# A change to a kernel

A Trainium2 kernel in Tile for eight cores. Each change is traced through the code before it is run; then its result is given, and at the end why.

## The inputs

From the reference program:

~~~python
kernel_name = 'mk_xattn_ffn_d2_seqx_r4_aa91db'
~~~

The reference program's inputs, by name, type and shape, before any split over the cores:

~~~text
x: bfloat16 [4, 512, 256]
ctx_1024: bfloat16 [4, 1024, 256]
L0_xattn_cos: bfloat16 [1024, 32]
L0_xattn_sin: bfloat16 [1024, 32]
L0_xattn_ln_lat_g: bfloat16 [256]
L0_xattn_ln_lat_b: bfloat16 [256]
L0_xattn_ln_ctx_g: bfloat16 [256]
L0_xattn_ln_ctx_b: bfloat16 [256]
L0_xattn_Wq: bfloat16 [256, 1024]
L0_xattn_Wkv: bfloat16 [256, 2048]
L0_xattn_Wo: bfloat16 [1024, 256]
L0_xattn_bo: bfloat16 [256]
L0_ffn_router_w: bfloat16 [8, 256]
L0_ffn_router_b: bfloat16 [8]
L0_ffn_expert_w: bfloat16 [8, 256, 256]
L0_ffn_expert_b: bfloat16 [8, 256]
L1_xattn_Wq: bfloat16 [256, 16, 64]
L1_xattn_bq: bfloat16 [16, 64]
L1_xattn_Wk: bfloat16 [256, 16, 64]
L1_xattn_bk: bfloat16 [16, 64]
L1_xattn_Wv: bfloat16 [256, 16, 64]
L1_xattn_bv: bfloat16 [16, 64]
L1_xattn_Wo: bfloat16 [16, 64, 256]
L1_xattn_bo: bfloat16 [256]
L1_ffn_Wq: bfloat16 [256, 512]
L1_ffn_Wk: bfloat16 [256, 512]
L1_ffn_Ws: bfloat16 [256, 40]
L1_ffn_Wd: bfloat16 [256, 40]
L1_ffn_Wv: bfloat16 [5, 256, 64]
L1_ffn_Wo: bfloat16 [5, 64, 256]
~~~

## The kernel

This version passes the check below. Parts that the changes do not touch are left out, as marked.

~~~python
import concourse.bass as bass
import concourse.tile as tile
from concourse import mybir
from concourse import replica_groups as RG
from concourse.masks import make_identity
BF = mybir.dt.bfloat16
F32 = mybir.dt.float32
U32 = mybir.dt.uint32
AF = mybir.ActivationFunctionType
ALU = mybir.AluOpType
AX = mybir.AxisListType
POOL = mybir.EngineType.Pool
EPS = 1e-5
# ... lines 14 to 33 left out
def kernel(tc, ins, outs):
    nc = tc.nc
    ins = {k: v[:] for k, v in ins.items()}
    PE, ACT, DVE, PL, SP = nc.tensor, nc.scalar, nc.vector, nc.gpsimd, nc.sync
    import contextlib
    from collections import deque
    I32 = mybir.dt.int32
    with contextlib.ExitStack() as es:
        W = es.enter_context(tc.sbuf_pool(name="w", bufs=1))
        R = es.enter_context(tc.sbuf_pool(name="r", bufs=3))
        ps = es.enter_context(tc.psum_pool(name="ps", bufs=2))
        es.enter_context(tc.manual_schedule())
        def wt(name, shape, dt=BF, tag=None):
            return W.tile(shape, dt, name=name, tag=tag or name, bufs=1)
        def pm(name, tag):
            return ps.tile([128, 512], F32, name=name, tag=tag, bufs=1)
        def pmb(name, tag):
            return ps.tile([128, 1024], BF, name=name, tag=tag, bufs=1)
        ctx = wt("ctx", [128, 4, 256])
        SP.dma_start(out=ctx[:], in_=ins["ctx_1024"][0].rearrange("(n p) d -> p n d", p=128))
        xin = wt("xin", [128, 2, 256])
        wkv0 = wt("wkv0", [128, 2, 2048], tag="A")
# ... lines 56 to 58 left out
        vrow, flat, r0 = {}, {}, 0
        for nm in ("L0_xattn_ln_ctx_g", "L0_xattn_ln_ctx_b", "L0_xattn_ln_lat_g", "L0_xattn_ln_lat_b", "L1_xattn_bq", "L1_xattn_bk", "L1_xattn_bv"):
            src = ins[nm]
# ... lines 62 to 75 left out
        SP.dma_start(out=cs[:, :, 2, :], in_=ins["L0_xattn_cos"].rearrange("(n p) d -> p n d", p=128))
        SP.dma_start(out=cs[:, :, 1, :], in_=ins["L0_xattn_sin"].rearrange("(n p) d -> p n d", p=128))
# ... lines 78 to 82 left out
        SP.dma_start(out=wkv0[:, :, 1024:1536], in_=kvsrc[:, :, 1024:1536])
        SP.dma_start(out=wkv0[:, :, 512:1024], in_=kvsrc[:, :, 512:1024])
        SP.dma_start(out=wq0[:, :, 512:1024], in_=q0src[:, :, 512:1024])
        SP.dma_start(out=wkv0[:, :, 1536:2048], in_=kvsrc[:, :, 1536:2048])
# ... lines 87 to 91 left out
        wv1 = load_w("wv1", ins["L1_xattn_Wv"].rearrange("d h k -> d (h k)"), 1024)
        ew = wt("ew", [128, 8, 2, 256], tag="B")
        SP.dma_start(out=ew[:], in_=ins["L0_ffn_expert_w"].rearrange("e (b p) d -> p e b d", p=128))
        wo0 = wt("wo0", [128, 8, 256])
        SP.dma_start(out=wo0[:], in_=ins["L0_xattn_Wo"].rearrange("(k p) f -> p k f", p=128))
        bo0 = wt("bo0", [1, 256])
        SP.dma_start(out=bo0[:], in_=ins["L0_xattn_bo"].unsqueeze(0))
        for nm in ("L1_xattn_bk", "L1_xattn_bq", "L1_xattn_bv"):
            vload(SP, nm)
        rw = wt("rw", [8, 256])
# ... lines 102 to 109 stand in the diff
        wkf = load_w("wkf", ins["L1_ffn_Wk"], 512)
        wsd = wt("wsd", [128, 2, 80])
        SP.dma_start(out=wsd[:, :, 0:40], in_=ins["L1_ffn_Ws"].rearrange("(k p) f -> p k f", p=128))
        SP.dma_start(out=wsd[:, :, 40:80], in_=ins["L1_ffn_Wd"].rearrange("(k p) f -> p k f", p=128))
# ... lines 114 to 118 left out
        SP.dma_start(out=wof[:, 0:2, :], in_=woflat[0:256, :].rearrange("(n p) f -> p n f", p=128))
        SP.dma_start(out=wof[0:64, 2, :], in_=woflat[256:320, :])
        late = {}
        def late_weights():
            late["wq1"] = a = wt("wq1", [128, 2, 1024], tag="wq")
            SP.dma_start(out=a[:], in_=ins["L1_xattn_Wq"].rearrange("(k p) h f -> p k (h f)", p=128))
            late["wo1"] = b = wt("wo1", [128, 8, 256], tag="wks")
# ... lines 126 to 136 stand in the diff
        PL.iota(iota8[:], pattern=[[1, 8]], base=0, channel_multiplier=0, allow_small_or_imprecise_dtypes=True)
# ... lines 138 to 144 stand in the diff
        k0r = [wt(f"k0r{g}", [128, 2, 512]) for g in range(4)]
        v0o = [wt(f"v0o{g}", [128, 4, 8, 65]) for g in range(2)]
        v0r = [wt(f"v0r{g}", [128, 4, 8, 65]) for g in range(2)]
        k1o = [wt(f"k1o{g}", [128, 2, 512]) for g in range(4)]
        k1r = [wt(f"k1r{g}", [128, 2, 512]) for g in range(4)]
        v1o = [wt(f"v1o{g}", [128, 4, 8, 65]) for g in range(2)]
        v1r = [wt(f"v1r{g}", [128, 4, 8, 65]) for g in range(2)]
        kfo = [wt(f"kfo{g}", [128, 4, 128]) for g in range(2)]
        kfr = [wt(f"kfr{g}", [128, 4, 128]) for g in range(2)]
        vfo = [wt(f"vfo{g}", [128, 8, 65]) for g in range(2)]
        vfr = [wt(f"vfr{g}", [128, 8, 65]) for g in range(2)]
# ... lines 156 to 163 left out
        def send(dst, src):
            s = cc.sems[sem_no[0]]
            sem_no[0] += 1
            for arm in tc.SwitchCoreId([POOL], n=128):
                cc.remote_dma(dst[:], src[:], remote_sem=s, **_route(arm, (arm.logical % 8) ^ 1))
            pending.append((dst, s))
        def recv(dst):
# ... lines 171 to 201 stand in the diff
                PE.transpose(p[:, k * 128:(k + 1) * 128], xn[:, k * 128:(k + 1) * 128], ident[:])
            return p
        def evac2(p):
            t = R.tile([128, 2, 128], BF, name="xnT", tag="xnT")
            DVE.tensor_copy(t[:], p[:, 0:256].rearrange("p (k t) -> p k t", k=2))
# ... lines 207 to 222 stand in the diff
        def swap_halves(hf, e0, e1):
            cols = slice(hf * 512, (hf + 1) * 512)
            for q, eng in ((0, e0), (1, e1)):
                for k in range(2):
# ... lines 227 to 229 left out
        swap_halves(0, ACT.copy, ACT.copy)
        PL.tensor_scalar(out=cs[:, :, 0, :], in0=cs[:, :, 1, :], scalar1=-1.0, scalar2=None, op0=ALU.mult)
        crep = wt("crep", [128, 4, 2, 4, 32])
        PL.tensor_copy(crep[:, :, 0], cs[:, :, 2, :].unsqueeze(2).to_broadcast([128, 4, 4, 32]))
# ... lines 234 to 240 stand in the diff
        DVE.tensor_scalar(out=ctxnT[:, 0, :], in0=pc[:, 0:512], scalar1=vcol("L0_xattn_ln_ctx_g", 0), scalar2=vcol("L0_xattn_ln_ctx_b", 0), op0=ALU.mult, op1=ALU.add)
        ACT.activation(out=ctxnT[:, 1, :], in_=pc[:, 512:1024], func=AF.Identity, scale=vcol("L0_xattn_ln_ctx_g", 1), bias=vcol("L0_xattn_ln_ctx_b", 1))
        ropeT = wt("ropeT", [128, 2, 512])
        pr = ps.tile([128, 2, 1024], BF, name="pr", tag="sc", bufs=2)
        for j in range(2):
            for i in range(4):
# ... lines 247 to 254 stand in the diff
            yield 1.05
            t1 = R.tile([128, 512], BF, name="t1", bufs=2)
# ... lines 257 to 263 stand in the diff
            for _ in g:
# ... lines 265 to 275 stand in the diff
            ln = R.tile([128, 256], BF, name="ln", tag="xn")
            DVE.tensor_scalar(out=ln[:], in0=xin[:, i, :], scalar1=xmv[:, i, 0:1], scalar2=rr[:, i:i + 1], op0=ALU.subtract, op1=ALU.mult)
            for k in range(2):
                PE.transpose(pl_[:, k, i * 128:(i + 1) * 128], ln[:, k * 128:(k + 1) * 128], ident[:])
        for k in range(2):
# ... lines 281 to 292 stand in the diff
                    PE.matmul(p[:, j * 256:(j + 1) * 256], wq0[:, k, pr_ * 128:(pr_ + 1) * 128], latT[:, k, :], start=(k == 0), stop=(k == 1))
            yield 0.53
            ACT.copy(q0[g][:], p[:].rearrange("p (j t) -> p j t", j=2))
        def v_task(dst, rem, lhs, w, off, hh, engs, bank):
            for i in range(4):
                p = pm("pv_", bank())
                for k in range(2):
                    PE.matmul(p[:], lhs[:, k, i * 128:(i + 1) * 128], w[:, k, off + hh * 512:off + (hh + 1) * 512], start=(k == 0), stop=(k == 1))
# ... lines 301 to 307 stand in the diff
                self.gen, self.lane, self.done, self.name = gen, lane, False, name
                tasks[name] = self
                lanes[lane].append(self)
        def step(lane):
            q = lanes[lane]
            while q:
                try:
                    return next(q[0].gen)
                except StopIteration:
                    q[0].done = True
                    q.popleft()
            return None
        def ensure(names):
            for nm in names:
                t = tasks[nm]
                n = 0
                while not t.done:
                    step(t.lane)
                    n += 1
                    assert n < 200, nm
        class Slot:
            def __init__(self, scores, cols, clip, pv, post, needs, needs_pv, rv=()):
                self.scores, self.cols, self.clip, self.pv, self.post = scores, cols, clip, pv, post
                self.needs, self.needs_pv, self.rv = needs, needs_pv, rv
                self.s = self.P = None
        def emit_scores(sl):
            ensure(sl.needs)
            sl.s = ps.tile([128, 2, 512], F32, name="s", tag="sc", bufs=2)
            sl.scores(sl.s)
        def emit_exp(sl):
            sl.P = R.tile([128, 2, 512], BF, name="P", tag="P", bufs=4)
            n = sl.cols
            ACT.activation(out=sl.P[:, :, 0:n], in_=sl.s[:, :, 0:n], func=AF.Exp, scale=0.125)
        def emit_clip(sl):
            if sl.clip:
                DVE.tensor_scalar(out=sl.P[:], in0=sl.P[:], scalar1=CLIP_LO, scalar2=CLIP_HI, op0=ALU.max, op1=ALU.min)
# ... lines 344 to 374 stand in the diff
            banks = {}
            left = {}
            out = []
            for pair, t, g in order:
                left[(pair // 2, t)] = left.get((pair // 2, t), 0) + 1
            for pair, t, g in order:
                def scores(s, pair=pair, t=t, g=g):
                    kt = (kr if g else ko)[pair // 2]
                    if g:
                        recv(kt)
                    for i in range(4):
                        for h in range(2):
                            rows = slice(64 * h, 64 * h + 64)
                            PE.matmul(s[:, h, i * 128:(i + 1) * 128], kt[rows, pair % 2, i * 128:(i + 1) * 128], q(pair, t)[rows], start=True, stop=True)
                def pv(P, pair=pair, t=t, g=g):
# ... lines 390 to 396 stand in the diff
                        recv(vt)
                    left[key] -= 1
                    for i in range(4):
                        for h in range(2):
                            PE.matmul(o[:, 2 * (pair % 2) + h, :], P[:, h, i * 128:(i + 1) * 128], vt[:, i, (pair % 4) * 2 + h, :], start=first and i == 0 and h == 0, stop=(g == 1 and i == 3), skip_group_check=True)
                def post(pair=pair, t=t):
                    key = (pair // 2, t)
                    if left[key] or (L, t, pair // 2) in normed:
                        return
                    normed.add((L, t, pair // 2))
                    o = banks[key]
                    rc = R.tile([128, 4], F32, name="rc")
                    DVE.reciprocal(out=rc[:], in_=o[:, :, 64])
                    DVE.tensor_tensor(out=on[L][t][:, 4 * (pair // 2):4 * (pair // 2) + 4, :], in0=o[:, :, 0:64], in1=rc[:].unsqueeze(2).to_broadcast([128, 4, 64]), op=ALU.mult)
                out.append(Slot(scores, 512, L == 0, pv, post, kneed(pair, t), vneed(pair)))
            return out
        ewT = wt("ewT", [128, 2, 8, 256])
# ... lines 414 to 420 stand in the diff
                            c = (k * 2 + j) * 256 + b * 128
# ... lines 422 to 428 stand in the diff
            DVE.tensor_copy(rwT[:], p[:, 0:16].rearrange("p (k e) -> p k e", k=2))
        def oproj(L, t, wo, bias, resid, tagT, tagO, res):
            oT = R.tile([128, 8, 128], BF, name="oT", tag="oT", bufs=2)
            po = None
            for g in range(4):
                while (L, t, g) not in normed:
                    yield 0.0
                p = pmb("oTp", tagT)
                for j in range(2):
                    pr_ = 2 * g + j
                    PE.transpose(p[:, j * 128:(j + 1) * 128], on[L][t][:, 2 * pr_:2 * pr_ + 2, :].rearrange("p h f -> p (h f)"), ident[:])
                yield 0.14
                DVE.tensor_copy(oT[:, 2 * g:2 * g + 2, :], p[:, 0:256].rearrange("p (k t) -> p k t", k=2))
                if tagO != tagT or g == 3:
                    if po is None:
                        po = pm("po", tagO)
                        PE.matmul(po[:, 0:256], ones[:], bias()[:], start=True, stop=False)
                    for k in (range(2 * g, 2 * g + 2) if tagO != tagT else range(8)):
                        PE.matmul(po[:, 0:256], oT[:, k, :], wo()[:, k, :], start=False, stop=(k == 7))
                    yield 0.3 if tagO != tagT else 1.2
            xo = R.tile([128, 256], F32, name="xo", tag="xres", bufs=4)
            DVE.tensor_tensor(out=xo[:], in0=po[:, 0:256], in1=resid(), op=ALU.add)
            res.append(xo)
        x1, x2, x3 = [[], []], [[], []], [[], []]
# ... lines 453 to 517 stand in the diff
            DVE.tensor_scalar(out=k1o[pr_ // 2][:, pr_ % 2, :], in0=p[:], scalar1=vcol("L1_xattn_bk", pr_), scalar2=None, op0=ALU.add)
            if pr_ % 2 == 1:
# ... lines 520 to 548 stand in the diff
            DVE.tensor_tensor(out=bo1v[:], in0=p[0:1, 0:256], in1=bo1[:], op=ALU.add)
        qf = {}
        mo = [wt(f"mo{t}", [128, 8, 5]) for t in range(2)]
        def top2(l, out, name):
# ... lines 553 to 558 left out
            DVE.tensor_tensor(out=E[:], in0=E[:], in1=tri[:].unsqueeze(1).to_broadcast([128, 8, 5, 5]), op=ALU.mult)
            DVE.tensor_tensor(out=G[:], in0=G[:], in1=E[:], op=ALU.add)
            rk = R.tile([128, 8, 5], F32, name=name + "rk", tag="rk")
            DVE.reduce_sum(out=rk[:], in_=G[:], axis=AX.X)
# ... lines 563 to 581 stand in the diff
            yield 0.95
            gl = R.tile([128, 2, 8, 5], F32, name="gl")
            DVE.tensor_copy(gl[:], pg[:, 0:80].rearrange("p (a h e) -> p a h e", a=2, e=5))
            ACT.copy(kfo[t][:], pk[:].rearrange("p (j t) -> p j t", j=4))
            send(kfr[t], kfo[t])
            xv = R.tile([128, 5, 64], BF, name="xv", bufs=2)
# ... lines 588 to 594 stand in the diff
            qf[t] = wt(f"qf{t}", [128, 4, 128], tag=f"q0_{t}")
            ACT.copy(qf[t][:], pq[:].rearrange("p (j t) -> p j t", j=4))
            mv_ = R.tile([128, 8, 5], F32, name="mv_")
            top2(gl[:, 0], mv_[:], nm + "v")
            DVE.tensor_scalar(out=sg[:], in0=sg[:], scalar1=1.0, scalar2=None, op0=ALU.add)
# ... lines 600 to 611 stand in the diff
            ACT.copy(vfo[t][:, :, 0:64], pvv[:].rearrange("p (h f) -> p h f", f=64))
# ... lines 613 to 657 stand in the diff
                    PE.matmul(p[0:n, b * 128:(b + 1) * 128], tmo[t][:, h].rearrange("p e f -> p (e f)")[:, b * 128:b * 128 + n], ident[:], start=(h == 0), stop=(h == 7))
# ... lines 659 to 665 stand in the diff
            DVE.tensor_tensor(out=yout[:, t, :], in0=po[:, 0:256], in1=x3[t][0][:], op=ALU.add)
            s = cc.sems[16 + t]
            for arm in tc.SwitchCoreId([POOL], n=128):
                cc.remote_dma(gat[:, arm.logical % 8, t, :], yout[:, t, :], remote_sem=s, **_route(arm, 0))
        def out_store(t):
            total = sum(_engines(r, 0) for r in range(8))
            for arm in tc.SwitchCoreId([POOL], n=128):
                if arm.logical % 8 == 0:
                    cc.wait_inc(cc.sems[16 + t], total, acquire=[gat[:, :, t, :]])
            SP.dma_start(out=outs[0].rearrange("b (h n p) f -> p (b h) n f", h=2, n=2)[:, :, t, :], in_=gat[:, :, t, :])
        act4 = [ACT.copy] * 4
        dve4 = [DVE.tensor_copy] * 4
        mix4 = [ACT.copy, DVE.tensor_copy] * 2
        run(q0_task(0))
# ... lines 680 to 688 stand in the diff
        for nm, g in [("v0_0", v0_task(0, act4)), ("k0_2", k0_task(2)), ("q0_1", q0_task(1)), ("k0_3", k0_task(3)),
# ... lines 690 to 696 stand in the diff
            for g_ in range(1, 4):
                order0 += [(2 * g_, t, 0), (2 * g_ + 1, t, 0), (2 * g_, t, 1), (2 * g_ + 1, t, 1)]
        order1 = []
        for t in range(2):
            for g_ in range(4):
                order1 += [(2 * g_, t, 0), (2 * g_ + 1, t, 0), (2 * g_, t, 1), (2 * g_ + 1, t, 1)]
        slots = attn_slots(0, order0, lambda p, t: q0[p // 2][:, p % 2, t * 128:(t + 1) * 128], k0o, k0r, v0o, v0r,
# ... lines 704 to 733 stand in the diff
~~~

## The check

Each version is built for the chip and then run in the instruction-level simulator with its race detector on. The run must end, and the outputs must be finite and agree with the reference within bounds. A version can fail by a data race, a semaphore race, a deadlock, NaN or inf, wrong values, a read of memory that it has not written, or a refusal by the build. The simulator fills memory that was never written with NaN and refuses most reads of bytes that still belong to an earlier tile. Tile gives a tile its slot at its first write; tiles of one tag take their slots in the order in which the code first writes them, while other ready work may be reordered; a deadlock over slots is found when the kernel is built.

## Change 1, to the kernel above

~~~diff
--- before.py
+++ after.py
@@ -102,8 +102,8 @@
         SP.dma_start(out=rw[:], in_=ins["L0_ffn_router_w"])
         rb = wt("rb", [1, 8])
         SP.dma_start(out=rb[:], in_=ins["L0_ffn_router_b"].unsqueeze(0))
-        eb = wt("eb", [1, 2048])
-        SP.dma_start(out=eb[:], in_=ins["L0_ffn_expert_b"].rearrange("e o -> (e o)").unsqueeze(0))
+        eb = wt("eb", [8, 256])
+        SP.dma_start(out=eb[:], in_=ins["L0_ffn_expert_b"])
         bo1 = wt("bo1", [1, 256])
         SP.dma_start(out=bo1[:], in_=ins["L1_xattn_bo"].unsqueeze(0))
         wqf = load_w("wqf", ins["L1_ffn_Wq"], 512)
@@ -126,11 +126,12 @@
             SP.dma_start(out=b[:], in_=ins["L1_xattn_Wo"].rearrange("(n a) k f -> (a k) n f", a=2))
         gat = wt("gat", [128, 8, 2, 256])
         ident = wt("ident", [128, 128])
+        DVE.memset(gat[:].bitcast(F32), 0.0)
+        epsc = wt("epsc", [128, 3], F32)
+        PL.memset(epsc[:, 0:1], EPS)
+        PL.memset(epsc[:, 1:2], EPS * EPS)
+        ACT.activation(out=epsc[:, 2:3], in_=epsc[:, 0:1], func=AF.Ln)
         make_identity(nc, ident[:])
-        DVE.memset(gat[:].bitcast(F32), 0.0)
-        warm = wt("warm", [128, 1], F32)
-        DVE.memset(warm[:], 0.0)
-        ACT.activation(out=warm[:], in_=warm[:], func=AF.Exp)
         ones = wt("ones", [1, 128])
         DVE.memset(ones[:], 1.0)
         iota8 = wt("iota8", [128, 8], F32)
@@ -138,7 +139,7 @@
         tri = wt("tri", [128, 5, 5])
         PL.memset(tri[:], 1.0)
         PL.affine_select(out=tri[:], in_=tri[:], compare_op=ALU.is_gt, fill=0.0, base=0, pattern=[[1, 5], [-1, 5]], channel_multiplier=0)
-        for i in range(9):
+        for i in range(14):
             wu = ps.tile([128, 2, 512], F32, name="wu", tag="sc", bufs=2)
             PE.matmul(wu[:, 0, :], gat[:, 0, 0, 0:128], gat[:, 1].rearrange("p n f -> p (n f)"), start=True, stop=True)
         k0o = [wt(f"k0o{g}", [128, 2, 512]) for g in range(4)]
@@ -171,31 +172,25 @@
             while any(d is dst for d, _ in pending):
                 d, s = pending.popleft()
                 cc.wait_inc(s, _engines(0, 1), acquire=[d[:]])
-        def rsqrt(vh, n, name):
-            y = R.tile([128, n], I32, name=name + "y", tag=f"ny{n}")
-            DVE.tensor_scalar(out=y[:], in0=vh.bitcast(I32), scalar1=1, scalar2=None, op0=ALU.logical_shift_right)
-            DVE.tensor_scalar(out=y[:], in0=y[:], scalar1=-1.0, scalar2=float(0x5F3759DF - 0x400000 - 2 ** 31), op0=ALU.mult, op1=ALU.add)
-            yf = y[:].bitcast(F32)
-            t = R.tile([128, n], F32, name=name + "t", tag=f"nt{n}")
-            for _ in range(3):
-                DVE.tensor_tensor(out=t[:], in0=yf, in1=yf, op=ALU.mult)
-                DVE.tensor_tensor(out=t[:], in0=t[:], in1=vh, op=ALU.mult)
-                DVE.scalar_tensor_tensor(out=yf, in0=t[:], scalar=1.5, in1=yf, op0=ALU.subtract, op1=ALU.mult)
-            return yf
+        def rsqrt(var, n, name, scale=1.0, eps=0):
+            y = R.tile([128, n], F32, name=name + "y", tag=f"ny{n}")
+            ACT.activation(out=y[:], in_=var, func=AF.Ln, scale=scale, bias=epsc[:, eps:eps + 1])
+            ACT.activation(out=y[:], in_=y[:], func=AF.Exp, scale=-0.5)
+            return y
         def stats(mv, src, n):
             for i in range(n):
                 st = R.tile([128, 6], F32, name="st", tag="st", bufs=4)
                 DVE.bn_stats(out=st[:], in_=src(i))
                 DVE.bn_aggr(out=mv[:, i, :], in_=st[:])
-        def ln_rows(src, name):
+        def ln_gen(src, name, res):
             mv = R.tile([128, 1, 2], F32, name=name + "mv", tag="mv1")
             stats(mv, lambda i: src, 1)
-            vh = R.tile([128, 1], F32, name=name + "vh", tag="vh1")
-            DVE.tensor_scalar(out=vh[:], in0=mv[:, :, 1], scalar1=EPS, scalar2=0.5, op0=ALU.add, op1=ALU.mult)
-            r = rsqrt(vh[:], 1, name)
+            yield 0
+            r = rsqrt(mv[:, :, 1], 1, name)
             xn = R.tile([128, 256], BF, name=name + "xn", tag="xn")
-            DVE.tensor_scalar(out=xn[:], in0=src, scalar1=mv[:, 0, 0:1], scalar2=r, op0=ALU.subtract, op1=ALU.mult)
-            return xn
+            DVE.tensor_scalar(out=xn[:], in0=src, scalar1=mv[:, 0, 0:1], scalar2=r[:, 0:1], op0=ALU.subtract, op1=ALU.mult)
+            res.append(xn)
+            yield 0
         def transpose2(xn, tag):
             p = pmb("pT", tag)
             for k in range(2):
@@ -207,16 +202,16 @@
             return t
         cmv = wt("cmv", [128, 4, 2], F32)
         stats(cmv, lambda i: ctx[:, i, :], 4)
-        cvh = wt("cvh", [128, 4], F32)
-        DVE.tensor_scalar(out=cvh[:], in0=cmv[:, :, 1], scalar1=EPS, scalar2=0.5, op0=ALU.add, op1=ALU.mult)
-        cr = rsqrt(cvh[:], 4, "c")
+        cr = rsqrt(cmv[:, :, 1], 4, "c")
+        xmv = wt("xmv", [128, 2, 2], F32)
+        stats(xmv, lambda i: xin[:, i, :], 2)
         ctxn = wt("ctxn", [128, 4, 256], tag="cn")
         for i in range(4):
             DVE.tensor_scalar(out=ctxn[:, i, :], in0=ctx[:, i, :], scalar1=cmv[:, i, 0:1], scalar2=cr[:, i:i + 1], op0=ALU.subtract, op1=ALU.mult)
         vc = wt("vc", [128, 32], F32)
         def vcol(nm, k):
             return vc[:, vrow[nm] + k:vrow[nm] + k + 1]
-        pv = pmb("pv", "mb")
+        pv = pmb("pv", "m1")
         PE.transpose(pv[:, 0:8], vec[0:8, :], ident[0:8, 0:8])
         ACT.copy(vc[:, 0:8], pv[:, 0:8])
         wks = wt("wks", [128, 2, 1024], tag="wks")
@@ -234,7 +229,7 @@
         for a in range(2):
             PL.tensor_copy(crep[:, :, 1, 2 * a:2 * a + 2, :], cs[:, :, 0:2, :])
         ctxnT = wt("ctxnT", [128, 2, 512])
-        pc = pmb("pc", "mc")
+        pc = pmb("pc", "m0")
         for k in range(2):
             for i in range(4):
                 PE.transpose(pc[:, k * 512 + i * 128:k * 512 + (i + 1) * 128], ctxn[:, i, k * 128:(k + 1) * 128], ident[:])
@@ -247,8 +242,8 @@
                 PE.transpose(pr[:, j, i * 128:(i + 1) * 128], crep[:, i, j].rearrange("p q f -> p (q f)"), ident[:])
         ACT.copy(ropeT[:], pr[:, :, 0:512])
         def k0_task(pr_, mov=False):
-            pa = pm("pka", "mc")
-            pb = pm("pkb", "mb")
+            pa = pm("pka", "m0")
+            pb = pm("pkb", "m1")
             for p_, w_ in ((pa, wkv0), (pb, wks)):
                 for k in range(2):
                     PE.matmul(p_[:], w_[:, k, pr_ * 128:(pr_ + 1) * 128], ctxnT[:, k, :], start=(k == 0), stop=(k == 1))
@@ -257,7 +252,7 @@
             t2 = R.tile([128, 512], BF, name="t2", bufs=2)
             DVE.tensor_tensor(out=t1[:], in0=pa[:], in1=ropeT[:, 0, :], op=ALU.mult)
             DVE.tensor_tensor(out=t2[:], in0=pb[:], in1=ropeT[:, 1, :], op=ALU.mult)
-            DVE.tensor_tensor(out=k0o[pr_ // 2][:, pr_ % 2, :], in0=t1[:], in1=t2[:], op=ALU.add)
+            (DVE if pr_ < 2 else PL).tensor_tensor(out=k0o[pr_ // 2][:, pr_ % 2, :], in0=t1[:], in1=t2[:], op=ALU.add)
             if pr_ % 2 == 1:
                 send(k0r[pr_ // 2], k0o[pr_ // 2])
         def run(g):
@@ -265,11 +260,7 @@
                 pass
         g0 = k0_task(0)
         next(g0)
-        xmv = wt("xmv", [128, 2, 2], F32)
-        stats(xmv, lambda i: xin[:, i, :], 2)
-        xvh = wt("xvh", [128, 2], F32)
-        DVE.tensor_scalar(out=xvh[:], in0=xmv[:, :, 1], scalar1=0.5 * (1.0 + EPS), scalar2=0.5 * EPS * EPS, op0=ALU.mult, op1=ALU.add)
-        rr = rsqrt(xvh[:], 2, "x")
+        rr = rsqrt(xmv[:, :, 1], 2, "x", scale=1.0 + EPS, eps=1)
         latT = wt("latT", [128, 2, 256])
         pl_ = ps.tile([128, 2, 1024], BF, name="pl", tag="sc", bufs=2)
         for i in range(2):
@@ -281,12 +272,8 @@
             ACT.activation(out=latT[:, k, :], in_=pl_[:, k, 0:256], func=AF.Identity, scale=vcol("L0_xattn_ln_lat_g", k), bias=vcol("L0_xattn_ln_lat_b", k))
         run(g0)
         q0 = [wt(f"q0_{g}", [128, 2, 256]) for g in range(4)]
-        alt = [0]
-        def nb():
-            alt[0] ^= 1
-            return "mb" if alt[0] else "mc"
         def q0_task(g):
-            p = pm("pq0", nb())
+            p = pm("pq0", "m2")
             for j in range(2):
                 pr_ = 2 * g + j
                 for k in range(2):
@@ -301,7 +288,7 @@
                 yield 0.53
                 engs[i](dst[hh][:, i, :, 0:64], p[:].rearrange("p (h f) -> p h f", f=64))
             send(rem[hh], dst[hh])
-        lanes = {"chain": deque(), "bulk": deque()}
+        lanes = {"chain": deque(), "bulk": deque(), "bulk2": deque()}
         tasks = {}
         class Task:
             def __init__(self, name, gen, lane):
@@ -344,31 +331,36 @@
         def pipeline(slots, events, budget):
             N = len(slots)
             acc = 0.0
+            rrl = [0]
             emit_scores(slots[0])
             for n in range(N + 2):
                 for f in events.get(n, ()):
                     f()
-                if n + 1 < N:
+                early = n + 1 < N and all(tasks[nm].done for nm in slots[n + 1].needs)
+                if early:
                     emit_scores(slots[n + 1])
                 if n < N:
                     emit_exp(slots[n])
+                if n >= 2 and slots[n - 2].post:
+                    slots[n - 2].post()
                 if 1 <= n <= N:
                     emit_clip(slots[n - 1])
-                if n >= 2 and slots[n - 2].post:
-                    slots[n - 2].post()
                 acc = min(acc + budget(n), 1.0)
-                c = step("chain")
-                acc -= c or 0
+                if acc > -0.5:
+                    acc -= step("chain") or 0
                 if 1 <= n <= N:
                     ensure(slots[n - 1].needs_pv)
                     slots[n - 1].pv(slots[n - 1].P)
-                c = step("chain")
-                acc -= c or 0
-                while acc > 0:
-                    c = step("bulk")
-                    if c is None:
-                        break
-                    acc -= c
+                if n + 1 < N and not early:
+                    emit_scores(slots[n + 1])
+                if acc > -0.2:
+                    acc -= step("chain") or 0
+                idle = 0
+                while acc > 0 and idle < 2:
+                    rrl[0] ^= 1
+                    c = step("bulk2" if rrl[0] else "bulk")
+                    idle = idle + 1 if c is None else 0
+                    acc -= c or 0
         on = [[wt(f"on{L}_{t}", [128, 16, 64]) for t in range(2)] for L in range(2)]
         normed = set()
         def attn_slots(L, order, q, ko, kr, vo, vr, kneed, vneed):
@@ -390,7 +382,7 @@
                     key = (pair // 2, t)
                     first = key not in banks
                     if first:
-                        banks[key] = ps.tile([128, 4, 65], F32, name="o", tag="o", bufs=2)
+                        banks[key] = ps.tile([128, 4, 65], F32, name="o", tag="m2" if (L, pair // 2, t) == (0, 0, 1) else "o", bufs=1)
                     o = banks[key]
                     vt = (vr if g else vo)[pair // 4]
                     if g:
@@ -414,7 +406,7 @@
         rwT = wt("rwT", [128, 2, 8])
         def moe_w_task():
             for e2 in range(4):
-                p = pmb("pe", "mb")
+                p = pmb("pe", "m2")
                 for k in range(2):
                     for j in range(2):
                         for b in range(2):
@@ -422,7 +414,7 @@
                             PE.transpose(p[:, c:c + 128], ew[:, 2 * e2 + j, b, k * 128:(k + 1) * 128], ident[:])
                 yield 0.53
                 (ACT.copy if e2 % 2 else DVE.tensor_copy)(ewT[:, :, 2 * e2:2 * e2 + 2, :], p[:].rearrange("p (k j o) -> p k j o", k=2, j=2))
-            p = pmb("prw", "mb")
+            p = pmb("prw", "m2")
             for k in range(2):
                 PE.transpose(p[:, k * 8:(k + 1) * 8], rw[:, k * 128:(k + 1) * 128], ident[0:8, 0:8])
             yield 0.1
@@ -453,65 +445,83 @@
         def moe(t):
             nm = f"m{t}"
             x1_ = x1[t][0]
-            xn = ln_rows(x1_[:], nm)
-            yield 0
-            yield 0
-            p = transpose2(xn, "mc")
+            xr = []
+            yield from ln_gen(x1_[:], nm, xr)
+            p = transpose2(xr[0], "m0")
             yield 0.14
             xT = evac2(p)
-            pl = pm(nm + "pl", "mc")
+            yield 0
+            pl = pm(nm + "pl", "m1")
             PE.matmul(pl[:, 0:8], ones[:], rb[:], start=True, stop=False)
             for k in range(2):
                 PE.matmul(pl[:, 0:8], xT[:, k, :], rwT[:, k, :], start=False, stop=(k == 1))
-            yield 0.2
+            def expert(e2, tag):
+                p = pm(nm + "pe", tag)
+                for k in range(2):
+                    PE.matmul(p[:], xT[:, k, :], ewT[:, k, 2 * e2:2 * e2 + 2, :].rearrange("p e o -> p (e o)"), start=(k == 0), stop=(k == 1))
+                return p
+            acc = R.tile([128, 256], F32, name=nm + "acc", tag="xres", bufs=4)
+            def select(e2, p):
+                for j in range(2):
+                    e = 2 * e2 + j
+                    DVE.scalar_tensor_tensor(out=acc[:], in0=p[:, j * 256:(j + 1) * 256], scalar=cw[:, e:e + 1], in1=(x1_ if e == 0 else acc)[:], op0=ALU.mult, op1=ALU.add)
+            pa = expert(0, "m0")
+            yield 0.6
             lg = R.tile([128, 8], F32, name="lg")
             DVE.tensor_copy(lg[:], pl[:, 0:8])
-            def expert(e2):
-                p = pm(nm + "pe", "mc")
-                PE.matmul(p[:], ones[:], eb[:, e2 * 512:(e2 + 1) * 512], start=True, stop=False)
-                for k in range(2):
-                    PE.matmul(p[:], xT[:, k, :], ewT[:, k, 2 * e2:2 * e2 + 2, :].rearrange("p e o -> p (e o)"), start=False, stop=(k == 1))
-                return p
-            p = expert(0)
             mx = R.tile([128, 8], F32, name="mx")
             DVE.max(out=mx[:], in_=lg[:])
+            nm_ = R.tile([128, 1], F32, name="nm")
+            DVE.tensor_scalar(out=nm_[:], in0=mx[:, 0:1], scalar1=-1.0, scalar2=None, op0=ALU.mult)
             ix = R.tile([128, 8], U32, name="ix")
             DVE.max_index(out=ix[:], in_max=mx[:], in_values=lg[:])
-            nm_ = R.tile([128, 1], F32, name="nm")
-            DVE.tensor_scalar(out=nm_[:], in0=mx[:, 0:1], scalar1=-1.0, scalar2=None, op0=ALU.mult)
             ixf = R.tile([128, 1], F32, name="ixf")
             DVE.tensor_copy(ixf[:], ix[:, 0:1])
+            pb = expert(1, "m1")
+            yield 0.53
             ex = R.tile([128, 8], F32, name="ex")
             sm = R.tile([128, 1], F32, name="sm")
             ACT.activation(out=ex[:], in_=lg[:], func=AF.Exp, bias=nm_[:], accum_out=sm[:])
-            yield 0.8
             cw = R.tile([128, 8], F32, name="cw")
             DVE.reciprocal(out=sm[:], in_=sm[:])
             DVE.tensor_scalar(out=cw[:], in0=iota8[:], scalar1=ixf[:], scalar2=sm[:], op0=ALU.is_equal, op1=ALU.mult)
-            acc = R.tile([128, 256], F32, name=nm + "acc", tag="xres", bufs=4)
-            for e2 in range(4):
-                if e2:
-                    p = expert(e2)
-                    yield 0.8
-                for j in range(2):
-                    e = 2 * e2 + j
-                    DVE.scalar_tensor_tensor(out=acc[:], in0=p[:, j * 256:(j + 1) * 256], scalar=cw[:, e:e + 1], in1=(x1_ if e == 0 else acc)[:], op0=ALU.mult, op1=ALU.add)
-            x2[t].append(acc)
+            cwb = R.tile([128, 8], BF, name="cwb")
+            DVE.tensor_copy(cwb[:], cw[:])
+            select(0, pa)
+            yield 0
+            pt = pmb(nm + "cwT", "m0")
+            PE.transpose(pt[0:8, 0:128], cwb[:], ident[:])
+            select(1, pb)
+            yield 0.07
+            cwT = R.tile([8, 128], BF, name="cwT")
+            DVE.tensor_copy(cwT[:], pt[0:8, 0:128])
+            pb = expert(2, "m1")
+            yield 0.53
+            pa = expert(3, "m0")
+            select(2, pb)
+            yield 0.53
+            pb = pm(nm + "eb", "m1")
+            PE.matmul(pb[:, 0:256], cwT[:], eb[:], start=True, stop=True)
+            select(3, pa)
+            yield 0.15
+            x2_ = R.tile([128, 256], F32, name=nm + "x2", tag="xres", bufs=4)
+            DVE.tensor_tensor(out=x2_[:], in0=pb[:, 0:256], in1=acc[:], op=ALU.add)
+            x2[t].append(x2_)
         ctxT = {}
         def ctxT_task():
             ctxT["t"] = wt("ctxT", [128, 2, 512], tag="cn")
-            p = pmb("pct", "mb")
+            p = pmb("pct", "m2")
             for k in range(2):
                 for i in range(4):
                     PE.transpose(p[:, k * 512 + i * 128:k * 512 + (i + 1) * 128], ctx[:, i, k * 128:(k + 1) * 128], ident[:])
             yield 0.53
             DVE.tensor_copy(ctxT["t"][:], p[:].rearrange("p (k s) -> p k s", k=2))
-            p = pmb("pvl", "mb")
+            p = pmb("pvl", "m2")
             PE.transpose(p[:, 0:24], vecl[:], ident[0:24, 0:24])
             yield 0.1
             DVE.tensor_copy(vc[:, 8:32], p[:, 0:24])
         def k1_task(pr_):
-            p = pm("pk1", "mb")
+            p = pm("pk1", "m2")
             for k in range(2):
                 PE.matmul(p[:], wk1[:, k, pr_ * 128:(pr_ + 1) * 128], ctxT["t"][:, k, :], start=(k == 0), stop=(k == 1))
             yield 0.53
@@ -520,29 +530,35 @@
                 send(k1r[pr_ // 2], k1o[pr_ // 2])
         q1 = [wt(f"q1_{t}", [128, 8, 128]) for t in range(2)]
         def q1_gen(t):
-            xn = ln_rows(x2[t][0][:], f"l1{t}")
-            yield 0
-            yield 0
-            p = transpose2(xn, "mc")
+            xr = []
+            yield from ln_gen(x2[t][0][:], f"l1{t}", xr)
+            p = transpose2(xr[0], "m0")
             yield 0.14
             xT = evac2(p)
-            for g in range(2):
-                p = pm("pq1", "mc")
-                for j in range(4):
-                    pr_ = 4 * g + j
-                    for k in range(2):
-                        PE.matmul(p[:, j * 128:(j + 1) * 128], late["wq1"][:, k, pr_ * 128:(pr_ + 1) * 128], xT[:, k, :], start=(k == 0), stop=(k == 1))
-                yield 0.53
-                DVE.tensor_tensor(out=q1[t][:, 4 * g:4 * g + 4, :], in0=p[:].rearrange("p (j t) -> p j t", j=4), in1=vc[:, vrow["L1_xattn_bq"] + 4 * g:vrow["L1_xattn_bq"] + 4 * g + 4].unsqueeze(2).to_broadcast([128, 4, 128]), op=ALU.add)
+            yield 0
+            ps_ = [None, None]
+            for g in range(3):
+                if g < 2:
+                    p = ps_[g] = pm("pq1", f"m{g}")
+                    for j in range(4):
+                        pr_ = 4 * g + j
+                        for k in range(2):
+                            PE.matmul(p[:, j * 128:(j + 1) * 128], late["wq1"][:, k, pr_ * 128:(pr_ + 1) * 128], xT[:, k, :], start=(k == 0), stop=(k == 1))
+                if g > 0:
+                    p = ps_[g - 1]
+                    h = g - 1
+                    DVE.tensor_tensor(out=q1[t][:, 4 * h:4 * h + 4, :], in0=p[:].rearrange("p (j t) -> p j t", j=4), in1=vc[:, vrow["L1_xattn_bq"] + 4 * h:vrow["L1_xattn_bq"] + 4 * h + 4].unsqueeze(2).to_broadcast([128, 4, 128]), op=ALU.add)
+                if g < 2:
+                    yield 0.53
         def chain0(t):
-            yield from oproj(0, t, lambda: wo0, lambda: bo0, lambda: xin[:, t, :], "mc", "mc", x1[t])
+            yield from oproj(0, t, lambda: wo0, lambda: bo0, lambda: xin[:, t, :], "m0", "m0", x1[t])
             yield from moe(t)
             yield from q1_gen(t)
         bo1v = wt("bo1v", [1, 256])
         def bias1_task():
             bvb = wt("bvb", [128, 8])
             DVE.tensor_copy(bvb[:], vc[:, vrow["L1_xattn_bv"]:vrow["L1_xattn_bv"] + 8])
-            p = pm("pbo", "mb")
+            p = pm("pbo", "m2")
             for k in range(8):
                 PE.matmul(p[0:1, 0:256], bvb[:, k:k + 1], late["wo1"][:, k, :], start=(k == 0), stop=(k == 7))
             yield 1.05
@@ -563,19 +579,20 @@
             DVE.tensor_scalar(out=out, in0=rk[:], scalar1=1.5, scalar2=None, op0=ALU.is_lt)
         def ffn_gen(t, tb):
             nm = f"f{t}"
-            xn = ln_rows(x3[t][0][:], nm)
-            yield 0
-            yield 0
-            p = transpose2(xn, "mc")
+            xr = []
+            yield from ln_gen(x3[t][0][:], nm, xr)
+            p = transpose2(xr[0], "m0")
             yield 0.14
             xT = evac2(p)
-            pk = pm(nm + "pk", tb)
+            if t == 0:
+                yield 0
+            pg = pm(nm + "pg", "m0")
+            for k in range(2):
+                PE.matmul(pg[:, 0:80], xT[:, k, :], wsd[:, k, :], start=(k == 0), stop=(k == 1))
+            pk = pm(nm + "pk", "m1")
             for j in range(4):
                 for k in range(2):
                     PE.matmul(pk[:, j * 128:(j + 1) * 128], wkf[:, k, j * 128:(j + 1) * 128], xT[:, k, :], start=(k == 0), stop=(k == 1))
-            pg = pm(nm + "pg", "mc")
-            for k in range(2):
-                PE.matmul(pg[:, 0:80], xT[:, k, :], wsd[:, k, :], start=(k == 0), stop=(k == 1))
             px = pg[:, 128:448]
             for k in range(2):
                 PE.matmul(px, xT[:, k, :], wvf[:, k].rearrange("p e f -> p (e f)"), start=(k == 0), stop=(k == 1))
@@ -588,7 +605,7 @@
             ACT.copy(xv[:], px.rearrange("p (e f) -> p e f", e=5))
             sg = R.tile([128, 8, 5], F32, name="sg")
             ACT.activation(out=sg[:], in_=gl[:, 0], func=AF.Exp, scale=-1.0)
-            pq = pm(nm + "pq", tb)
+            pq = pm(nm + "pq", "m1")
             for j in range(4):
                 for k in range(2):
                     PE.matmul(pq[:, j * 128:(j + 1) * 128], wqf[:, k, j * 128:(j + 1) * 128], xT[:, k, :], start=(k == 0), stop=(k == 1))
@@ -600,12 +617,17 @@
             DVE.reciprocal(out=sg[:], in_=sg[:])
             wv = R.tile([128, 8, 5], BF, name="wv")
             DVE.tensor_tensor(out=wv[:], in0=sg[:], in1=mv_[:], op=ALU.mult)
+            wvf_ = R.tile([128, 8, 5], F32, name="wvf_", tag="rk")
+            if t == 1:
+                DVE.tensor_tensor(out=wvf_[:], in0=sg[:], in1=mv_[:], op=ALU.mult)
             yield 0.53
             tmp = R.tile([128, 5, 8, 64], BF, name="tmpv", bufs=1)
-            for e in (4, 0, 1, 2, 3):
+            for h in range(8 if t == 1 else 0):
+                ACT.mul(tmp[:, 3, h, :], xv[:, 3, :], wvf_[:, h, 3:4])
+            for e in ((4, 0, 1, 2) if t == 1 else (4, 0, 1, 2, 3)):
                 (PL if e == 4 else DVE).tensor_tensor(out=tmp[:, e], in0=xv[:, e, :].unsqueeze(1).to_broadcast([128, 8, 64]), in1=wv[:, :, e].unsqueeze(2).to_broadcast([128, 8, 64]), op=ALU.mult)
             yield 0
-            pvv = pm(nm + "pvv", "mc")
+            pvv = pm(nm + "pvv", "m0")
             for e in range(5):
                 PE.matmul(pvv[:], ident[:], tmp[:, e].rearrange("p h f -> p (h f)"), start=(e == 0), stop=(e == 4))
             yield 1.3
@@ -613,45 +635,53 @@
             send(vfr[t], vfo[t])
             top2(gl[:, 1], mo[t][:], nm + "o")
         def chain1(t, tagO, tb):
-            yield from oproj(1, t, lambda: late["wo1"], lambda: bo1v, lambda: x2[t][0][:], "mc", tagO, x3[t])
+            yield from oproj(1, t, lambda: late["wo1"], lambda: bo1v, lambda: x2[t][0][:], "m0", tagO, x3[t])
             yield from ffn_gen(t, tb)
         tmo = {}
         fbank = {}
-        def ffn_slot(pair, t, kh):
+        def ffn_slot(units):
             def scores(s):
-                recv(kfr[kh])
-                for i, kt in enumerate((kfo[kh], kfr[kh])):
+                for u, (pair, t, kh) in enumerate(units):
+                    recv(kfr[kh])
+                    for i, kt in enumerate((kfo[kh], kfr[kh])):
+                        for h in range(2):
+                            rows = slice(64 * h, 64 * h + 64)
+                            c = (2 * u + i) * 128
+                            PE.matmul(s[:, h, c:c + 128], kt[rows, pair, :], qf[t][rows, pair, :], start=True, stop=True)
+            def bank(pair, t):
+                key = t if pair < 3 else 2
+                return key, (2 * pair if pair < 3 else 2 * t)
+            def pv(P):
+                for u, (pair, t, kh) in enumerate(units):
+                    key, c = bank(pair, t)
+                    first = key not in fbank
+                    if first:
+                        fbank[key] = ps.tile([128, 6, 65], F32, name=f"fo{key}", tag=("o", "m2", "m1")[key], bufs=1)
+                    o = fbank[key]
+                    recv(vfr[kh])
+                    for i, vt in enumerate((vfo[kh], vfr[kh])):
+                        for h in range(2):
+                            b = (2 * u + i) * 128
+                            PE.matmul(o[:, c + h, :], P[:, h, b:b + 128], vt[:, 2 * pair + h, :], start=first and i == 0 and h == 0, stop=(kh == 1 and i == 1), skip_group_check=True)
+            def post():
+                for pair, t, kh in units:
+                    if kh == 0:
+                        continue
+                    if t not in tmo:
+                        tmo[t] = wt(f"tmo{t}", [128, 8, 5, 64], tag="AB"[t])
+                    key, c = bank(pair, t)
+                    o = fbank[key]
+                    rc = R.tile([128, 2], F32, name="rcf")
+                    DVE.reciprocal(out=rc[:], in_=o[:, c:c + 2, 64])
+                    nf = R.tile([128, 2, 64], BF, name="nf")
+                    DVE.tensor_tensor(out=nf[:], in0=o[:, c:c + 2, 0:64], in1=rc[:].unsqueeze(2).to_broadcast([128, 2, 64]), op=ALU.mult)
                     for h in range(2):
-                        rows = slice(64 * h, 64 * h + 64)
-                        PE.matmul(s[:, h, i * 128:(i + 1) * 128], kt[rows, pair, :], qf[t][rows, pair, :], start=True, stop=True)
-            def pv(P):
-                key = t if pair < 3 else 2
-                first = key not in fbank
-                if first:
-                    fbank[key] = ps.tile([128, 6, 65], F32, name="fo", tag="o", bufs=2) if key < 2 else ps.tile([128, 6, 65], F32, name="fo3", tag="mb", bufs=1)
-                o = fbank[key]
-                c = 2 * pair if pair < 3 else 2 * t
-                recv(vfr[kh])
-                for i, vt in enumerate((vfo[kh], vfr[kh])):
-                    for h in range(2):
-                        PE.matmul(o[:, c + h, :], P[:, h, i * 128:(i + 1) * 128], vt[:, 2 * pair + h, :], start=first and i == 0 and h == 0, stop=(kh == 1 and i == 1), skip_group_check=True)
-            def post():
-                if kh == 0:
-                    return
-                if t not in tmo:
-                    tmo[t] = wt(f"tmo{t}", [128, 8, 5, 64], tag="AB"[t])
-                o = fbank[t if pair < 3 else 2]
-                c = 2 * pair if pair < 3 else 2 * t
-                rc = R.tile([128, 2], F32, name="rcf")
-                DVE.reciprocal(out=rc[:], in_=o[:, c:c + 2, 64])
-                mr = R.tile([128, 2, 5], F32, name="mr")
-                DVE.tensor_tensor(out=mr[:], in0=mo[t][:, 2 * pair:2 * pair + 2, :], in1=rc[:].unsqueeze(2).to_broadcast([128, 2, 5]), op=ALU.mult)
-                for h in range(2):
-                    DVE.tensor_tensor(out=tmo[t][:, 2 * pair + h], in0=o[:, c + h, 0:64].unsqueeze(1).to_broadcast([128, 5, 64]), in1=mr[:, h, :].unsqueeze(2).to_broadcast([128, 5, 64]), op=ALU.mult)
-            return Slot(scores, 256, False, pv, post, [f"chain1_{kh}", f"chain1_{t}"], [])
+                        (PL if pair == 0 else DVE).tensor_tensor(out=tmo[t][:, 2 * pair + h], in0=nf[:, h, :].unsqueeze(1).to_broadcast([128, 5, 64]), in1=mo[t][:, 2 * pair + h, :].unsqueeze(2).to_broadcast([128, 5, 64]), op=ALU.mult)
+            need = [f"chain1_{kh}" for _, _, kh in units] + [f"chain1_{t}" for _, t, _ in units]
+            return Slot(scores, 256 * len(units), False, pv, post, need, [])
         yout = wt("yout", [128, 2, 256])
         def ffn_out(t):
-            p = pm("pcT", "mc")
+            p = pm("pcT", "m0")
             for b in range(3):
                 n = 128 if b < 2 else 64
                 for h in range(8):
@@ -659,7 +689,7 @@
             cT = R.tile([128, 3, 128], BF, name="cT")
             ACT.copy(cT[:, 0:2, :], p[:, 0:256].rearrange("p (b t) -> p b t", b=2))
             DVE.tensor_copy(cT[0:64, 2, :], p[0:64, 256:384])
-            po = pm("pfo", "mc")
+            po = pm("pfo", "m0" if t == 0 else "o")
             for b in range(3):
                 n = 128 if b < 2 else 64
                 PE.matmul(po[:, 0:256], cT[0:n, b, :], wof[0:n, b, :], start=(b == 0), stop=(b == 2))
@@ -680,9 +710,9 @@
         run(k0_task(1))
         swap_halves(1, PL.tensor_copy, PL.tensor_copy)
         def v0_task(hh, engs):
-            return v_task(v0o, v0r, ctxnT, wkv0, 1024, hh, engs, nb)
+            return v_task(v0o, v0r, ctxnT, wkv0, 1024, hh, engs, lambda: "m2")
         def v1_task(hh, engs):
-            return v_task(v1o, v1r, ctxT["t"], wv1, 0, hh, engs, lambda: "mb")
+            return v_task(v1o, v1r, ctxT["t"], wv1, 0, hh, engs, lambda: "m2")
         def late_task():
             late_weights()
             yield 0
@@ -690,7 +720,7 @@
                       ("k0_4", k0_task(4)), ("q0_2", q0_task(2)), ("v0_1", v0_task(1, act4)), ("k0_5", k0_task(5)),
                       ("k0_6", k0_task(6)), ("q0_3", q0_task(3)), ("k0_7", k0_task(7)), ("late", late_task()),
                       ("ctxT", ctxT_task()), ("moew", moe_w_task())]:
-            Task(nm, g, "bulk")
+            Task(nm, g, "bulk" if nm.startswith("k0") else "bulk2")
         tasks["k0_0"] = tasks["k0_1"] = tasks["q0_0"] = Done = type("D", (), {"done": True})
         order0 = [(0, 0, 0), (1, 0, 0), (0, 1, 0), (1, 1, 0), (0, 0, 1), (1, 0, 1), (0, 1, 1), (1, 1, 1)]
         for t in range(2):
@@ -704,30 +734,30 @@
                            lambda p, t: [f"k0_{p | 1}", f"q0_{p // 2}"], lambda p: [f"v0_{p // 4}"])
         slots += attn_slots(1, order1, lambda p, t: q1[t][:, p, :], k1o, k1r, v1o, v1r,
                             lambda p, t: [f"k1_{p | 1}", f"chain0_{t}"], lambda p: [f"v1_{p // 4}"])
-        slots += [ffn_slot(p, 0, 0) for p in range(3)]
-        nA = len(slots)
-        slots += [ffn_slot(3, 0, 0)] + [ffn_slot(p, 1, 0) for p in range(4)]
-        slots += [ffn_slot(p, 0, 1) for p in range(4)] + [ffn_slot(p, 1, 1) for p in range(4)]
+        units = [(p, 0, 0) for p in range(4)] + [(p, 1, 0) for p in range(4)] + [(p, 0, 1) for p in range(4)] + [(p, 1, 1) for p in range(4)]
+        slots += [ffn_slot(units[0:2]), ffn_slot(units[2:3])]
+        slots += [ffn_slot(units[i:i + 2]) for i in range(3, 16, 2)]
         def at_L0B():
             Task("chain0_0", chain0(0), "chain")
             for p in range(4):
-                Task(f"k1_{p}", k1_task(p), "bulk")
-            Task("bias1", bias1_task(), "bulk")
+                Task(f"k1_{p}", k1_task(p), "bulk2")
+            Task("bias1", bias1_task(), "bulk2")
         def add_v1_0():
-            Task("v1_0", v1_task(0, mix4), "bulk")
+            Task("v1_0", v1_task(0, mix4), "bulk2")
         def at_L1A():
             Task("chain0_1", chain0(1), "chain")
             for p in range(4, 8):
-                Task(f"k1_{p}", k1_task(p), "bulk")
-            Task("v1_1", v1_task(1, mix4), "bulk")
+                Task(f"k1_{p}", k1_task(p), "bulk2")
+            Task("v1_1", v1_task(1, mix4), "bulk2")
         def at_L1B():
-            Task("chain1_0", chain1(0, "mc", "mc"), "chain")
-            Task("chain1_1", chain1(1, "mb", "mb"), "chain")
-        def flushA():
-            ensure(["chain1_0"])
-        events = {17: [lambda: ensure(["late"]), at_L0B], 20: [lambda: ensure(["ctxT"]), add_v1_0], 26: [at_L1A], 46: [at_L1B]}
-        pipeline(slots, events, lambda n: 0.9 if n < 20 else 0.55)
-        for t in range(2):
-            ffn_out(t)
-        for t in range(2):
-            out_store(t)
+            Task("chain1_0", chain1(0, "m0", "m0"), "chain")
+            Task("chain1_1", chain1(1, "m1", "m1"), "chain")
+        def fo(t):
+            def g():
+                ffn_out(t)
+                yield 0
+            Task(f"ffo{t}", g(), "chain")
+        events = {17: [lambda: ensure(["k0_7", "late"]), at_L0B], 20: [lambda: ensure(["ctxT"]), add_v1_0], 26: [at_L1A], 46: [at_L1B], 73: [lambda: fo(0)], 75: [lambda: fo(1)]}
+        pipeline(slots, events, lambda n: 0.75 if n < 20 else 0.6)
+        out_store(0)
+        out_store(1)
~~~

### Trace

1. Hunks in order.
 - `eb` goes from [1, 2048] to [8, 256], loaded whole.
 - `warm` is replaced by `epsc` [128, 3] F32; `gat` is cleared earlier; warm-up matmuls go from 9 to 14 on tag "sc".
 - `rsqrt` becomes ACT `Ln` then `Exp`; `ln_rows` becomes the generator `ln_gen`; `cvh` and `xvh` go.
 - PSUM tags "mb" and "mc" become "m0", "m1", "m2". Tag "o" drops from bufs 2 to 1, and the layer-0 group-0 t=1 accumulator takes "m2".
 - `lanes` gains "bulk2"; `pipeline` moves `post` ahead of `clip`, allows late scores, and alternates the two bulk lanes.
 - `moe` adds the expert bias through `cwT`/`eb` and a new tile `x2_` on "xres".
 - `q1_gen` uses "m0"/"m1"; `ffn_gen` moves to "m0"/"m1" and gives some products to ACT.
 - `ffn_slot` takes two units, adds `nf`, and puts pair 0 on PL; `ffn_out` becomes chain tasks.

2. PSUM space. "sc" is [128, 2, 512] F32, 4 KiB and so two banks, times 2 = 4 banks. "m0", "m1", "m2" and "o" take one each. `o` is 4*65*4 = 1040 bytes, and `fo` is 6*65*4 = 1560 bytes. The total is 8 banks, the size the Trainium skill gives for PSUM. Space closes.

3. `epsc` and `rsqrt`. `PL.memset(epsc[:, 0:1], EPS)` and the second memset come before the `Ln` that reads column 0 and writes column 2. `rsqrt` reads only columns 0 and 1. exp(-0.5*ln(var+eps)) is var^-0.5, and with scale 1+EPS and bias EPS*EPS it matches the removed `xvh` formula. `r[:, 0:1]` and `rr[:, i:i + 1]` fit the new tile. Closed.

4. Expert bias. `cw` is one-hot times the gate. `pt[0:8, 0:128]` is the transpose of [128, 8] and goes to `cwT` [8, 128]; `PE.matmul(pb[:, 0:256], cwT[:], eb[:], ...)` has K = 8 on both operands. The gate times the expert's bias is what the old bias inside the selected sum gave. `select` reads `cw` only after it is assigned. Closed on values.

5. GpSimd operands. `(DVE if pr_ < 2 else PL)` reads `t1`, `t2` and writes `k0o`, all SBUF. The PL multiply in `post` reads `nf` and `mo`, also SBUF. No PSUM operand reaches GpSimd.

6. Tag "o" with one buffer. Key (0,0) is last accumulated by slot 5 and normalised by `post` in trip 7; the next "o" user, key (1,0), starts with slot 8's `pv` in trip 9. Key (1,0) ends with slot 11, whose `post` is in trip 13, before slot 12's `pv` in the same trip. The moved `post` line closes this.

7. Tag "m2" is shared by the accumulator of key (0,1) and by all of lane "bulk2": `q0_task`, `v_task` and later tasks. Does any bulk2 task ask for "m2" while the accumulator is open? It opens at `pv` of slot 2, `(0, 1, 0)`, in trip 3. Its last accumulation is slot 7, `(1, 1, 1)`, in trip 8; the `post` that reads it fully is in trip 9.

8. Trips by hand. bulk2 is v0_0, q0_1, q0_2, v0_1, q0_3, ...; bulk is k0_2, k0_3, ....
 - Trip 0: acc = 0.75. bulk2 starts v0_0 (0.53), acc 0.22; bulk starts k0_2 (1.05), acc -0.83.
 - Trip 1: acc = -0.08. `ensure(slots[n - 1].needs_pv)` finishes v0_0. In `step`, `StopIteration` pops and `while q` goes on, so the same call starts q0_1 and its "m2" tile. No bulk work follows.
 - Trip 2: acc = 0.67. bulk2 evacuates q0_1 and, in the same call, starts q0_2 on "m2"; acc 0.14. bulk ends k0_2 and starts k0_3; acc -0.91.
 - Trip 3: acc = -0.16. `pv` of slot 2 opens the accumulator on "m2" while q0_2's tile still lacks its `ACT.copy`. No bulk step.
 - Trip 4: acc = 0.59. bulk2 emits q0_2's `ACT.copy(q0[g][:], ...)`, pops it, and the same `while q` starts v0_1: `p = pm("pv_", bank())` with bank "m2", then its matmuls.

9. First overlap, q0_2 against the accumulator. PE waits at slot 2's `pv` for a copy emitted one trip later. On ACT that copy stands behind exp of slot 4, whose scores were emitted in trip 3 before the `pv` (slot 4 needs only k0_1 and q0_0, both done). The copy can run, so this overlap resolves.

10. Second overlap, v0_1 against the accumulator. v0_1's tile is first written after the accumulator in code order, so it needs the slot that the accumulator frees only after the `post` of slot 7. The matmuls of v0_1 come in trip 4; `pv` of slots 6 and 7, which must precede that `post`, come on the same PE in trips 7 and 8. In written order PE waits at v0_1 for a release that depends on later PE instructions.

11. Does ACT add to it? After trip 4, acc is 0.06, k0_3 yields to k0_4 and acc falls to -0.99; trip 5 gives -0.24, trip 6 gives 0.51. In trip 6 bulk2 emits v0_1's first ACT evacuation (`act4`) and a second "m2" tile. On ACT that evacuation precedes exp of slot 7, and slot 7's exp must run before `pv` of slot 7. So ACT closes the same cycle.

12. Can reordering break it? Other ready work may move ahead of a tile waiting for its slot; then PE could take slots 4 to 7 first, since none needs v0_1 (`lambda p: [f"v0_{p // 4}"]` asks for v0_1 only from pair 4). But the whole kernel stands under `tc.manual_schedule()`, which points to the written order being kept, and events such as `ensure(["k0_7", "late"])` guard tags by written order. No such guard stands over trips 3 to 9 for "m2".

13. "xres" has 4 buffers and now three tiles per half: x1, acc, x2_. The seventh tile, x3 of t=0, reads `x2[0]`. Taking slots from a free pool, x1 of t=1 is already free and this works; under strict rotation the seventh would want x2_0's own slot. This is possible, not certain.

14. The tail. fo keys take "o", "m2", "m1". Key 2 on "m1" first opens in the slot pairing (3,0,0) with (0,1,0), whose `need` lists `chain1_1`, so chain1's "m1" users are done. `ffn_out(1)` takes "o" at event 75, after half 0's posts. No fault here.

15. Weighing. Values, operands, space and the tail close. The risky place is "m2": key (0,1) holds it over trips 3 to 9 while v0_1 asks for it in trip 4, before the PE and ACT instructions that would free it. With the written order kept this is a cycle over a slot, to be found at the build; only reordering would save it. "xres" is a lesser suspicion of the same kind. The forecast is a deadlock.

Verdict before the run: it deadlocks (chance of passing: 27 in 100).

### Result

The version deadlocked.

~~~text
concourse.bass_interp.DeadlockException: Deadlock detected!
Tile wq1_1562 (needed by I-1563, InstDMACopy from kernel.py::124) is waiting for a slot of tag 'wq' of pool 'w' (bufs=1); all of that tag's slots are held by wq0_118.
Tile pv__781 (needed by I-782, InstMatmult from kernel.py::287) is waiting for a slot of tag 'm2' of pool 'ps' (bufs=1); all of that tag's slots are held by o_751.
If the tiles on a line above must be live at the same time, raise bufs= for their tag or give some of them another tag.
Core 0, ins I-783, InstMatmult from kernel.py::287 deadlocked waiting for instruction I-782, InstMatmult from kernel.py::287 to start in instruction I-783
Core 0, ins I-920, InstMatmult from kernel.py::249 deadlocked waiting for instruction I-783, InstMatmult from kernel.py::287 to start in instruction I-920
Core 0, ins I-921, InstMatmult from kernel.py::249 deadlocked waiting for instruction I-920, InstMatmult from kernel.py::249 to start in instruction I-921
Core 0, ins I-922, InstMatmult from kernel.py::249 deadlocked waiting for instruction I-921, InstMatmult from kernel.py::249 to start in instruction I-922
Core 0, ins I-925, InstMatmult from kernel.py::380 deadlocked waiting for instruction I-923, InstMatmult from kernel.py::249 to start in instruction I-925
Core 0, ins I-926, InstMatmult from kernel.py::380 deadlocked waiting for instruction I-925, InstMatmult from kernel.py::380 to start in instruction I-926
Core 0, ins I-927, InstMatmult from kernel.py::380 deadlocked waiting for instruction I-925, InstMatmult from kernel.py::380 to start in instruction I-927
Core 0, ins I-928, InstMatmult from kernel.py::380 deadlocked waiting for instruction I-925, InstMatmult from kernels/tile_own_f
~~~

## Trying a fix

Steps 10 and 11 found it: pv__781 wants m2, o_751 holds it; I-925 queues behind I-782, and the cut message's wq1_1562 follows. Finishing t=0 before t=1 lets both accumulators use o. Separately, N is 73, so event 75 never fires; half 1's output must follow pipeline.

~~~diff
--- before.py
+++ after.py
@@ -383,5 +383,5 @@
                     first = key not in banks
                     if first:
-                        banks[key] = ps.tile([128, 4, 65], F32, name="o", tag="m2" if (L, pair // 2, t) == (0, 0, 1) else "o", bufs=1)
+                        banks[key] = ps.tile([128, 4, 65], F32, name="o", tag="o", bufs=1)
                     o = banks[key]
                     vt = (vr if g else vo)[pair // 4]
@@ -723,5 +723,5 @@
             Task(nm, g, "bulk" if nm.startswith("k0") else "bulk2")
         tasks["k0_0"] = tasks["k0_1"] = tasks["q0_0"] = Done = type("D", (), {"done": True})
-        order0 = [(0, 0, 0), (1, 0, 0), (0, 1, 0), (1, 1, 0), (0, 0, 1), (1, 0, 1), (0, 1, 1), (1, 1, 1)]
+        order0 = [(0, 0, 0), (1, 0, 0), (0, 0, 1), (1, 0, 1), (0, 1, 0), (1, 1, 0), (0, 1, 1), (1, 1, 1)]
         for t in range(2):
             for g_ in range(1, 4):
@@ -758,6 +758,8 @@
                 yield 0
             Task(f"ffo{t}", g(), "chain")
-        events = {17: [lambda: ensure(["k0_7", "late"]), at_L0B], 20: [lambda: ensure(["ctxT"]), add_v1_0], 26: [at_L1A], 46: [at_L1B], 73: [lambda: fo(0)], 75: [lambda: fo(1)]}
+        events = {17: [lambda: ensure(["k0_7", "late"]), at_L0B], 20: [lambda: ensure(["ctxT"]), add_v1_0], 26: [at_L1A], 46: [at_L1B], 73: [lambda: fo(0)]}
         pipeline(slots, events, lambda n: 0.75 if n < 20 else 0.6)
+        fo(1)
+        ensure(["ffo0", "ffo1"])
         out_store(0)
         out_store(1)
~~~

Key (0,0) now ends with slot 3, whose post in trip 5 precedes slot 4's pv; key (0,1) ends before slot 8 in the same way. Lane bulk2 then owns m2 until the tail. The first remote keys are read two slots earlier, after k0_1 was sent, and v0_0 is sent before slot 2's pv. Both output tasks are drained. The remaining risk is another hidden fault, such as xres or the unwritten wvf_ tile. Chance of passing: 77 in 100.

The patched version passed the check.

The run confirms that the three hunks together pass the check; the patched version was not run on a chip. No run tested the output hunk alone, so the second fault rests on the count. The patch cures the slot cycle. It gives up having both halves' group-0 accumulators open at once, and the two local-key slots of half 1 that stood before the first remote keys. The worries about xres and `wvf_` named before the run did not come true. That half 1's output "must follow pipeline" is too strict: its last `post`, of slot 72, stands in trip 74 ahead of that trip's chain steps, so a task added at event 74 and drained by the same `ensure` would also come after it (not run).

## Why change 1 failed

The rule, in the message and in the check's slot rule: a tile first written later on a one-buffer tag waits until the earlier holder is released. That wait alone is no fault; it is a deadlock here because the release needs the `pv` of slots 6 and 7, which stand behind the waiting matmul on PE. Before the change "o" had two buffers, so both halves' group-0 accumulators could stay open while the background tasks used "mb" and "mc".

The second fault has a rule of its own: an event runs only if its key is a trip that the loop reaches. `range(N + 2)` ends at 74 for N = 32 + 32 + 9 = 73. Before the change both `ffn_out` calls stood after `pipeline`, where no trip count could drop one. This fault was not run alone.

On a chip. The build stops while the instructions are being ordered, so no program exists and nothing reaches a chip.

The trace in hindsight. The forecast was right, and by the true cause. Steps 8 and 10 decided it: the recount of acc (0.59 in trip 4) puts v0_1 on "m2" one trip after the accumulator opened. Step 14 is false in its last claim, "`ffn_out(1)` takes "o" at event 75", and so in "No fault here": that call never happens. Half 1 of `yout` would never be written or sent, and on the core with `arm.logical % 8 == 0` the DMA in `out_store(1)`, which reads the `gat` half named in `acquire=`, would wait for a count that nobody supplies (not run). Step 15 repeats the error where it says that the tail closes. Step 6 has its trips right, but its last sentence, "The moved `post` line closes this", is false: `post` stood ahead of `pv` in each trip before the change too, and the move only puts it ahead of `emit_clip`.

Step 12 rested on a guess about `tc.manual_schedule()`; the message settles it, since PE instructions wait for their predecessors. Step 9's harmless overlap is consistent with the message, where `o_751` holds the slot. The "xres" lines that step 13 doubted are unchanged in the patched version, which passed, so that doubt did not come true. Two slips decide nothing: step 3 should give (var+eps)^-0.5, and step 7's "all of lane" should except `late`, which takes no PSUM tile.

To carry over. When a change lends a shared one-buffer PSUM tag to an accumulator that stays open over several pipeline trips, trace which background task asks for that tag before the accumulator's last matmul and read. When slots are merged, recount the trips and check that every event key is still reached.
